# Pool per-layer sums over all 128 partitions, with one logits tile per layer feeding the first top layer

A Trainium2 kernel in raw Bass, reviewed for correctness before it was run.

## The reference

~~~python
import numpy as np
import jax
import jax.numpy as jnp
def _softmax(x, axis=-1):
    return jax.nn.softmax(x, axis=axis)
def _gelu(x):
    return jax.nn.gelu(x, approximate=True)
def _silu(x):
    return jax.nn.silu(x)
def _sigmoid(x):
    return jax.nn.sigmoid(x)
def _layernorm(x, axis=-1, eps=1e-05):
    m = jnp.mean(x, axis=axis, keepdims=True)
    v = jnp.var(x, axis=axis, keepdims=True)
    return (x - m) / jnp.sqrt(v + eps)
def _scatter_add(tgt, idx, src, axis=0):
    return tgt.at[idx].add(src)
def _segment_sum(src, seg, n):
    return jax.ops.segment_sum(src, seg, n)
kernel_name = 'mk_dlrm_tower_d1_rec_r8_ad3c55'
def setup_inputs(seed: int=0):
    np.random.seed(seed)
    _w = jnp.asarray
    def _rec_inputs():
        import jax
        import jax.numpy as jnp
        _tk = jax.random.key(seed)
        dense_ctx = jax.random.normal(jax.random.fold_in(_tk, 190), (2048, 16), jnp.float32)
        ids = jnp.stack([jax.random.randint(jax.random.fold_in(_tk, 200 + f), (2048,), 0, v, jnp.int32) for f, v in enumerate([125000, 1250, 1250, 1000, 12500, 1250, 1000, 125000, 12500, 1250, 12500, 125000, 125000, 12500, 12500, 1000, 125000, 125000, 12500, 125000, 12500, 1000, 125000, 12500, 1000, 1250, 12500, 1250, 125000, 12500, 1000, 12500, 1250, 1250, 1000, 12500, 125000, 1000, 1000])], axis=1)
        tbl_0 = 0.05 * jax.random.normal(jax.random.fold_in(_tk, 500 + 0), (125000, 16), jnp.float32)
        tbl_1 = 0.05 * jax.random.normal(jax.random.fold_in(_tk, 500 + 1), (1250, 16), jnp.float32)
        tbl_2 = 0.05 * jax.random.normal(jax.random.fold_in(_tk, 500 + 2), (1250, 16), jnp.float32)
        tbl_3 = 0.05 * jax.random.normal(jax.random.fold_in(_tk, 500 + 3), (1000, 16), jnp.float32)
        tbl_4 = 0.05 * jax.random.normal(jax.random.fold_in(_tk, 500 + 4), (12500, 16), jnp.float32)
        tbl_5 = 0.05 * jax.random.normal(jax.random.fold_in(_tk, 500 + 5), (1250, 16), jnp.float32)
        tbl_6 = 0.05 * jax.random.normal(jax.random.fold_in(_tk, 500 + 6), (1000, 16), jnp.float32)
        tbl_7 = 0.05 * jax.random.normal(jax.random.fold_in(_tk, 500 + 7), (125000, 16), jnp.float32)
        tbl_8 = 0.05 * jax.random.normal(jax.random.fold_in(_tk, 500 + 8), (12500, 16), jnp.float32)
        tbl_9 = 0.05 * jax.random.normal(jax.random.fold_in(_tk, 500 + 9), (1250, 16), jnp.float32)
        tbl_10 = 0.05 * jax.random.normal(jax.random.fold_in(_tk, 500 + 10), (12500, 16), jnp.float32)
        tbl_11 = 0.05 * jax.random.normal(jax.random.fold_in(_tk, 500 + 11), (125000, 16), jnp.float32)
        tbl_12 = 0.05 * jax.random.normal(jax.random.fold_in(_tk, 500 + 12), (125000, 16), jnp.float32)
        tbl_13 = 0.05 * jax.random.normal(jax.random.fold_in(_tk, 500 + 13), (12500, 16), jnp.float32)
        tbl_14 = 0.05 * jax.random.normal(jax.random.fold_in(_tk, 500 + 14), (12500, 16), jnp.float32)
        tbl_15 = 0.05 * jax.random.normal(jax.random.fold_in(_tk, 500 + 15), (1000, 16), jnp.float32)
        tbl_16 = 0.05 * jax.random.normal(jax.random.fold_in(_tk, 500 + 16), (125000, 16), jnp.float32)
        tbl_17 = 0.05 * jax.random.normal(jax.random.fold_in(_tk, 500 + 17), (125000, 16), jnp.float32)
        tbl_18 = 0.05 * jax.random.normal(jax.random.fold_in(_tk, 500 + 18), (12500, 16), jnp.float32)
        tbl_19 = 0.05 * jax.random.normal(jax.random.fold_in(_tk, 500 + 19), (125000, 16), jnp.float32)
        tbl_20 = 0.05 * jax.random.normal(jax.random.fold_in(_tk, 500 + 20), (12500, 16), jnp.float32)
        tbl_21 = 0.05 * jax.random.normal(jax.random.fold_in(_tk, 500 + 21), (1000, 16), jnp.float32)
        tbl_22 = 0.05 * jax.random.normal(jax.random.fold_in(_tk, 500 + 22), (125000, 16), jnp.float32)
        tbl_23 = 0.05 * jax.random.normal(jax.random.fold_in(_tk, 500 + 23), (12500, 16), jnp.float32)
        tbl_24 = 0.05 * jax.random.normal(jax.random.fold_in(_tk, 500 + 24), (1000, 16), jnp.float32)
        tbl_25 = 0.05 * jax.random.normal(jax.random.fold_in(_tk, 500 + 25), (1250, 16), jnp.float32)
        tbl_26 = 0.05 * jax.random.normal(jax.random.fold_in(_tk, 500 + 26), (12500, 16), jnp.float32)
        tbl_27 = 0.05 * jax.random.normal(jax.random.fold_in(_tk, 500 + 27), (1250, 16), jnp.float32)
        tbl_28 = 0.05 * jax.random.normal(jax.random.fold_in(_tk, 500 + 28), (125000, 16), jnp.float32)
        tbl_29 = 0.05 * jax.random.normal(jax.random.fold_in(_tk, 500 + 29), (12500, 16), jnp.float32)
        tbl_30 = 0.05 * jax.random.normal(jax.random.fold_in(_tk, 500 + 30), (1000, 16), jnp.float32)
        tbl_31 = 0.05 * jax.random.normal(jax.random.fold_in(_tk, 500 + 31), (12500, 16), jnp.float32)
        tbl_32 = 0.05 * jax.random.normal(jax.random.fold_in(_tk, 500 + 32), (1250, 16), jnp.float32)
        tbl_33 = 0.05 * jax.random.normal(jax.random.fold_in(_tk, 500 + 33), (1250, 16), jnp.float32)
        tbl_34 = 0.05 * jax.random.normal(jax.random.fold_in(_tk, 500 + 34), (1000, 16), jnp.float32)
        tbl_35 = 0.05 * jax.random.normal(jax.random.fold_in(_tk, 500 + 35), (12500, 16), jnp.float32)
        tbl_36 = 0.05 * jax.random.normal(jax.random.fold_in(_tk, 500 + 36), (125000, 16), jnp.float32)
        tbl_37 = 0.05 * jax.random.normal(jax.random.fold_in(_tk, 500 + 37), (1000, 16), jnp.float32)
        tbl_38 = 0.05 * jax.random.normal(jax.random.fold_in(_tk, 500 + 38), (1000, 16), jnp.float32)
        _rk = jax.random.fold_in(_tk, 7)
        W_top1 = 0.0606339 * jax.random.normal(jax.random.fold_in(_tk, 801), (272, 512), jnp.float32)
        W_top2 = 0.0441942 * jax.random.normal(jax.random.fold_in(_tk, 802), (512, 256), jnp.float32)
        W_top3 = 0.0625 * jax.random.normal(jax.random.fold_in(_tk, 803), (256, 1), jnp.float32)
        b_top1 = jnp.zeros((512,), jnp.float32)
        b_top2 = jnp.zeros((256,), jnp.float32)
        return (dense_ctx, ids, tbl_0, tbl_1, tbl_2, tbl_3, tbl_4, tbl_5, tbl_6, tbl_7, tbl_8, tbl_9, tbl_10, tbl_11, tbl_12, tbl_13, tbl_14, tbl_15, tbl_16, tbl_17, tbl_18, tbl_19, tbl_20, tbl_21, tbl_22, tbl_23, tbl_24, tbl_25, tbl_26, tbl_27, tbl_28, tbl_29, tbl_30, tbl_31, tbl_32, tbl_33, tbl_34, tbl_35, tbl_36, tbl_37, tbl_38, W_top1, b_top1, W_top2, b_top2, W_top3)
    dense_ctx, ids, tbl_0, tbl_1, tbl_2, tbl_3, tbl_4, tbl_5, tbl_6, tbl_7, tbl_8, tbl_9, tbl_10, tbl_11, tbl_12, tbl_13, tbl_14, tbl_15, tbl_16, tbl_17, tbl_18, tbl_19, tbl_20, tbl_21, tbl_22, tbl_23, tbl_24, tbl_25, tbl_26, tbl_27, tbl_28, tbl_29, tbl_30, tbl_31, tbl_32, tbl_33, tbl_34, tbl_35, tbl_36, tbl_37, tbl_38, W_top1, b_top1, W_top2, b_top2, W_top3 = _rec_inputs()
    def _L0_rec_setup():
        import jax, jax.numpy as jnp
        import numpy as np
        B, F0, D = (256, 39, 16)
        LAYER_SIZES = [128, 128, 128]
        key = jax.random.key(seed)
        ks = jax.random.split(key, 1 + 2 * len(LAYER_SIZES))
        inputs = jax.random.normal(ks[0], (B, F0, D), dtype=jnp.float32)
        out = {'inputs': inputs}
        field_nums = [F0]
        for i, size in enumerate(LAYER_SIZES):
            fk = field_nums[-1]
            fan_in = F0 * fk
            scale = np.sqrt(2.0 / (fan_in + size)).astype(np.float32)
            out[f'w{i}'] = jax.random.normal(ks[1 + 2 * i], (F0, fk, size), dtype=jnp.float32) * scale
            out[f'b{i}'] = jnp.zeros((size,), dtype=jnp.float32)
            field_nums.append(size // 2)
        return out
    _L0_rec_all = _L0_rec_setup()
    _L0_rec_in = {k: v for k, v in _L0_rec_all.items() if k in ('w0', 'w1', 'w2', 'b0', 'b1', 'b2')}
    del _L0_rec_all
    return {'dense_ctx': dense_ctx, 'ids': ids, 'tbl_0': tbl_0, 'tbl_1': tbl_1, 'tbl_2': tbl_2, 'tbl_3': tbl_3, 'tbl_4': tbl_4, 'tbl_5': tbl_5, 'tbl_6': tbl_6, 'tbl_7': tbl_7, 'tbl_8': tbl_8, 'tbl_9': tbl_9, 'tbl_10': tbl_10, 'tbl_11': tbl_11, 'tbl_12': tbl_12, 'tbl_13': tbl_13, 'tbl_14': tbl_14, 'tbl_15': tbl_15, 'tbl_16': tbl_16, 'tbl_17': tbl_17, 'tbl_18': tbl_18, 'tbl_19': tbl_19, 'tbl_20': tbl_20, 'tbl_21': tbl_21, 'tbl_22': tbl_22, 'tbl_23': tbl_23, 'tbl_24': tbl_24, 'tbl_25': tbl_25, 'tbl_26': tbl_26, 'tbl_27': tbl_27, 'tbl_28': tbl_28, 'tbl_29': tbl_29, 'tbl_30': tbl_30, 'tbl_31': tbl_31, 'tbl_32': tbl_32, 'tbl_33': tbl_33, 'tbl_34': tbl_34, 'tbl_35': tbl_35, 'tbl_36': tbl_36, 'tbl_37': tbl_37, 'tbl_38': tbl_38, 'W_top1': W_top1, 'b_top1': b_top1, 'W_top2': W_top2, 'b_top2': b_top2, 'W_top3': W_top3, 'L0_rec_w0': _L0_rec_in['w0'], 'L0_rec_w1': _L0_rec_in['w1'], 'L0_rec_w2': _L0_rec_in['w2'], 'L0_rec_b0': _L0_rec_in['b0'], 'L0_rec_b1': _L0_rec_in['b1'], 'L0_rec_b2': _L0_rec_in['b2']}
def reference(dense_ctx, ids, tbl_0, tbl_1, tbl_2, tbl_3, tbl_4, tbl_5, tbl_6, tbl_7, tbl_8, tbl_9, tbl_10, tbl_11, tbl_12, tbl_13, tbl_14, tbl_15, tbl_16, tbl_17, tbl_18, tbl_19, tbl_20, tbl_21, tbl_22, tbl_23, tbl_24, tbl_25, tbl_26, tbl_27, tbl_28, tbl_29, tbl_30, tbl_31, tbl_32, tbl_33, tbl_34, tbl_35, tbl_36, tbl_37, tbl_38, W_top1, b_top1, W_top2, b_top2, W_top3, L0_rec_w0, L0_rec_w1, L0_rec_w2, L0_rec_b0, L0_rec_b1, L0_rec_b2):
    import jax
    import jax.numpy as jnp
    def _L0_rec_ref(inputs, w0, w1, w2, b0, b1, b2):
        import jax, jax.numpy as jnp
        import numpy as np
        B, F0, D = (256, 39, 16)
        LAYER_SIZES = [128, 128, 128]
        x0 = inputs
        xk = inputs
        params = [(w0, b0), (w1, b1), (w2, b2)]
        n_layers = len(params)
        direct = []
        for idx, (W, b) in enumerate(params):
            z = jnp.einsum('bhd,bkd,hks->bsd', x0, xk, W) + b[None, :, None]
            z = jax.nn.relu(z)
            if idx != n_layers - 1:
                half = z.shape[1] // 2
                xk = z[:, :half, :]
                direct.append(z[:, half:, :])
            else:
                direct.append(z)
        logit = jnp.sum(jnp.concatenate(direct, axis=1), axis=-1)
        return logit
    e = jnp.stack([tbl_0[ids[:, 0]], tbl_1[ids[:, 1]], tbl_2[ids[:, 2]], tbl_3[ids[:, 3]], tbl_4[ids[:, 4]], tbl_5[ids[:, 5]], tbl_6[ids[:, 6]], tbl_7[ids[:, 7]], tbl_8[ids[:, 8]], tbl_9[ids[:, 9]], tbl_10[ids[:, 10]], tbl_11[ids[:, 11]], tbl_12[ids[:, 12]], tbl_13[ids[:, 13]], tbl_14[ids[:, 14]], tbl_15[ids[:, 15]], tbl_16[ids[:, 16]], tbl_17[ids[:, 17]], tbl_18[ids[:, 18]], tbl_19[ids[:, 19]], tbl_20[ids[:, 20]], tbl_21[ids[:, 21]], tbl_22[ids[:, 22]], tbl_23[ids[:, 23]], tbl_24[ids[:, 24]], tbl_25[ids[:, 25]], tbl_26[ids[:, 26]], tbl_27[ids[:, 27]], tbl_28[ids[:, 28]], tbl_29[ids[:, 29]], tbl_30[ids[:, 30]], tbl_31[ids[:, 31]], tbl_32[ids[:, 32]], tbl_33[ids[:, 33]], tbl_34[ids[:, 34]], tbl_35[ids[:, 35]], tbl_36[ids[:, 36]], tbl_37[ids[:, 37]], tbl_38[ids[:, 38]]], axis=1)
    z = _L0_rec_ref(e, L0_rec_w0, L0_rec_w1, L0_rec_w2, L0_rec_b0, L0_rec_b1, L0_rec_b2)
    z = z.reshape(z.shape[0], -1)
    h = jnp.concatenate([z, dense_ctx], axis=1)
    h = jnp.maximum(h @ W_top1 + b_top1, 0.0)
    h = jnp.maximum(h @ W_top2 + b_top2, 0.0)
    y = h @ W_top3
    return y
_drawn_inputs = setup_inputs
def setup_inputs(seed=0):
    import zlib
    import numpy as np
    out = dict(_drawn_inputs(seed))
    spreads = {'b_top1': (0.0, 2.0),
     'b_top2': (0.0, 2.0),
     'L0_rec_b0': (0.0, 0.345),
     'L0_rec_b1': (0.0, 0.517),
     'L0_rec_b2': (0.0, 0.8)}
    factors = {'tbl_0': 8.0,
     'tbl_1': 8.0,
     'tbl_2': 8.0,
     'tbl_3': 8.0,
     'tbl_4': 8.0,
     'tbl_5': 8.0,
     'tbl_6': 8.0,
     'tbl_7': 8.0,
     'tbl_8': 8.0,
     'tbl_9': 8.0,
     'tbl_10': 8.0,
     'tbl_11': 8.0,
     'tbl_12': 8.0,
     'tbl_13': 8.0,
     'tbl_14': 8.0,
     'tbl_15': 8.0,
     'tbl_16': 8.0,
     'tbl_17': 8.0,
     'tbl_18': 8.0,
     'tbl_19': 8.0,
     'tbl_20': 8.0,
     'tbl_21': 8.0,
     'tbl_22': 8.0,
     'tbl_23': 8.0,
     'tbl_24': 8.0,
     'tbl_25': 8.0,
     'tbl_26': 8.0,
     'tbl_27': 8.0,
     'tbl_28': 8.0,
     'tbl_29': 8.0,
     'tbl_30': 8.0,
     'tbl_31': 8.0,
     'tbl_32': 8.0,
     'tbl_33': 8.0,
     'tbl_34': 8.0,
     'tbl_35': 8.0,
     'tbl_36': 8.0,
     'tbl_37': 8.0,
     'tbl_38': 8.0,
     'L0_rec_w0': 8.0,
     'L0_rec_w1': 6.137,
     'L0_rec_w2': 4.692,
     'dense_ctx': 8.0}
    for name, (base, spread) in spreads.items():
        noise = np.random.default_rng([zlib.crc32(name.encode()), seed]).standard_normal(out[name].shape)
        drawn = base * np.exp(spread * noise) if base else spread * noise
        out[name] = jnp.asarray(drawn.astype(out[name].dtype))
    for name, factor in factors.items():
        out[name] = (out[name] * factor).astype(out[name].dtype)
    return out
~~~

## The kernel before

This version failed with a data race:

~~~text
RaceCondition: Serialization hazard (Pool instruction with Q7 core 4 reading SBUF partitions 64-79 then Pool instruction with Q7 core 0 reading SBUF partitions 64-79): the earlier instruction completes at semaphore $107 >= 1040 and engine Pool has only waited for $107 >= 624 when the current instruction issues; two Q7 cores both reading, or both writing, the same 16 SBUF partitions at the same time can corrupt data and hang the Pool engine (seen on trn2 hardware). Make the Pool engine wait for the earlier instruction's completion before it issues the current one.
Earlier instruction:
I-350 :  PL DMACopy out=[dt.float32@emb_set+400:[[624, 128], [1, 16]]] in=[dt.float32@in_tbl_25_set:[[16, 1250], [1, 16]], dt.int32@ids_sb_set+25:[[39, 128], [1, 1]], R[Pool_last_index_348]] queue=qPoolDynamic mode=Copy oob_is_err=True cce_op=AluOpType.bypass single_packet=False ant_dge_precooked=False  update:S[gathered]+=16
Current instruction:
I-353 :  PL TensorTensor wait:S[summed]>=2 out=[dt.float32@half_sum_set+16384:[[256, 64], [1, 256]]] in=[dt.float32@r1_set+32768:[[512, 64], [1, 256]], dt.float32@r1_set+33024:[[512, 64], [1, 256]]] op=AluOpType.add  update:S[halved]++1
~~~

~~~python
from contextlib import ExitStack
import concourse.bass as bass
from concourse import mybir
FP32 = mybir.dt.float32
FP32R = mybir.dt.float32r
I32 = mybir.dt.int32
ALU = mybir.AluOpType
ACT = mybir.ActivationFunctionType
B, F0, D = 2048, 39, 16
S = 128
HALF = S // 2
U1, U2, DENSE = 512, 256, 16
BT = B // 128
DQ = 4
SLOTS = BT * D // DQ
C = DQ * 128
HG, KG = 5, 4
NB0 = 7
STEPS = 20
PER_IT = 4 * STEPS
RING = 4
LAG = 3
CHUNKS = [(0, 0, 2, 2), (0, 2, 2, 2), (0, 4, 2, 2), (0, 6, 1, 1)]
for _layer in (1, 2):
    for _kg in range(KG):
        CHUNKS += [(_layer, _kg * HG, 3, 2), (_layer, _kg * HG + 3, 2, 1)]
LAST = {0: 3, 1: 11, 2: 19}
FIRST = {0: 0, 1: 4, 2: 12}
SPLIT_HG = (0, 1, 3)
FULL_HG = (2, 4)
MAX_SPLIT = 2
SUM_STEP = {0: LAST[0] + LAG + 1, 1: LAST[1] + LAG + 1, 2: LAST[2] + LAG + 1 - STEPS}
GATHERS = F0 // 3
SIDE_FIRST = 4
N_X = 1 + HG + 1
def pool_split(q, j):
    layer, _, _, ns = CHUNKS[j % STEPS]
    if layer == 0:
        return 1 if ns == 2 else 0
    if q == 3:
        return 1
    return 1 if ns == 1 or j % 4 == 0 else 0
def has_chunk(t):
    g, layer = t // STEPS, CHUNKS[t % STEPS][0]
    return t >= 0 and layer <= g < SLOTS + layer
def chunks(t):
    return sum(has_chunk(s) for s in range(t + 1))
def pool_subs(t):
    return sum(has_chunk(s) and pool_split(s // STEPS % 4, s % STEPS) > 0 for s in range(t + 1))
def dve_subs(t):
    return sum(has_chunk(s) and CHUNKS[s % STEPS][3] > pool_split(s // STEPS % 4, s % STEPS)
               for s in range(t + 1))
def column_of(t, layer):
    g, j = t // STEPS, t % STEPS
    if t < 0 or j != SUM_STEP[layer]:
        return None
    c = g - layer - (1 if layer == 2 else 0)
    return c if 0 <= c < SLOTS else None
def sums(t):
    return sum(column_of(s, layer) is not None for s in range(t + 1) for layer in range(3))
def later_sums(t):
    return sum((column_of(s, layer) or 0) % 4 > 0 for s in range(t + 1) for layer in range(3))
def lows(t):
    return sum(column_of(s, layer) is not None for s in range(t + 1) for layer in range(2))
def side_use(t):
    g, j = t // STEPS, t % STEPS
    if t < 0:
        return None
    if g + 1 < SLOTS and SIDE_FIRST <= j < SIDE_FIRST + N_X:
        return ("x", j - SIDE_FIRST)
    if g % 4 == 2 and 1 <= g // 4 <= BT and j in (13, 15, 17):
        return ("top", (j - 13) // 2)
    return None
def sides(t):
    return N_X + sum(side_use(s) is not None for s in range(t + 1))
TOP_DONE = 2 * STEPS + 17
N_LOADS = 5 + 4 + 6
_known = {}
def count(events, it, j):
    def at(n):
        key = (events, n, j)
        if key not in _known:
            _known[key] = events(PER_IT * n + j)
        return _known[key]
    if isinstance(it, int):
        return at(it)
    each = at(2) - at(1)
    assert all(at(n) == at(1) + (n - 1) * each for n in range(2, BT - 1))
    return it * each + (at(1) - each)
def wait(engine, sem, value):
    if not isinstance(value, int) or value > 0:
        engine.wait_ge(sem, value)
def build(nc, ids, tables, dense_t, w0a, w0b, w1, w2, biases, wt1, wt1d, wt2, wt3, bt1, bt2,
          sel_in, ident_in, out):
    ctx = ExitStack()
    with ctx:
        def sb(name, shape, dt=FP32):
            return ctx.enter_context(nc.sbuf_tensor(name, shape, dt))
        def sem(name):
            return ctx.enter_context(nc.semaphore(name))
        ids_sb = sb("ids_sb", [128, F0], I32)
        emb = sb("emb", [128, F0 * D])
        emb_hl = sb("emb_hl", [128, 2, F0, D], FP32R)
        x_t = sb("x_t", [128, 2, C], FP32R)
        x_rep = sb("x_rep", [128, 4, HG, C])
        x_rep0 = sb("x_rep0", [128, 2, C])
        prod = sb("prod", [128, RING, 3, C])
        prod_h = sb("prod_h", [128, RING, MAX_SPLIT, C], FP32R)
        prod_l = sb("prod_l", [128, RING, MAX_SPLIT, C], FP32R)
        NS = len(SPLIT_HG)
        w0h = sb("w0h", [128, NB0, S], FP32R)
        w0l = sb("w0l", [128, NB0, S], FP32R)
        wh = {n: sb(f"w{n}h", [128, KG, NS, S], FP32R) for n in (1, 2)}
        wl = {n: sb(f"w{n}l", [128, KG, NS, S], FP32R) for n in (1, 2)}
        wf = {n: sb(f"w{n}f", [128, KG, HG - NS, S]) for n in (1, 2)}
        sel = sb("sel", [128, HG + 1 + NB0 + KG, 128], FP32R)
        SEL_X, SEL_ROT, SEL_K = 0, HG + 1, HG + 1 + NB0
        ident = sb("ident", [128, 128])
        bias = sb("bias", [128, 3])
        r = {n: sb(f"r{n}", [128, C]) for n in range(3)}
        xk = {n: sb(f"xk{n}", [128, 2, C], FP32R) for n in range(2)}
        half_sum = sb("half_sum", [128, 2, 128])
        dim_sum = sb("dim_sum", [128, 128])
        acc = {n: sb(f"acc{n}", [128, 128]) for n in range(3)}
        logit01 = sb("logit01", [128, 128])
        logit2 = sb("logit2", [128, 128])
        wt1_sb = sb("wt1_sb", [128, 2, U1])
        wt1d_sb = sb("wt1d_sb", [DENSE, U1])
        wt2_sb = sb("wt2_sb", [128, U1 // 128, U2])
        wt3_sb = sb("wt3_sb", [128, U2 // 128])
        bt1_sb = sb("bt1_sb", [128, U1 // 128])
        bt2_sb = sb("bt2_sb", [128, U2 // 128])
        dense_sb = sb("dense_sb", [DENSE, 128])
        h1 = sb("h1", [128, U1 // 128, 128])
        h2 = sb("h2", [128, U2 // 128, 128])
        y_sb = sb("y_sb", [1, 128])
        z = [ctx.enter_context(nc.psum_tensor(f"z{n}", [128, C], FP32)) for n in range(3)]
        rep = ctx.enter_context(nc.psum_tensor("rep", [128, 4, C], FP32))
        side = ctx.enter_context(nc.psum_tensor("side", [128, C], FP32))
        stage1 = prod[:, 0:2].rearrange("p r t c -> p (r t c)")[:, 0:KG * HG * S]
        stage2 = prod[:, 2:4].rearrange("p r t c -> p (r t c)")[:, 0:KG * HG * S]
        stage = {1: stage1.rearrange("p (k h s) -> p k h s", k=KG, h=HG),
                 2: stage2.rearrange("p (k h s) -> p k h s", k=KG, h=HG)}
        stage0 = x_rep[:, 3].rearrange("p t c -> p (t c)")
        stage0a = stage0[:, 0:NB0 * S]
        stage0b = stage0[:, NB0 * S:2 * NB0 * S]
        stage_sel = x_rep[:, 2].rearrange("p t c -> p (t c)")[:, 0:(SEL_K + KG) * 128]
        consts_in = sem("consts_in")
        weights_in = sem("weights_in")
        sel_ready = sem("sel_ready")
        w0_sum = sem("w0_sum")
        wh_ready = sem("wh_ready")
        wl_ready = sem("wl_ready")
        ids_in = sem("ids_in")
        gathered = sem("gathered")
        emb_h = sem("emb_h")
        emb_l = sem("emb_l")
        dense_in = sem("dense_in")
        selected = sem("selected")
        multiplied = sem("multiplied")
        rounded = sem("rounded")
        low_dve = sem("low_dve")
        low_pool = sem("low_pool")
        contracted = sem("contracted")
        side_ready = sem("side_ready")
        side_read = sem("side_read")
        layer_read = sem("layer_read")
        xk_low = sem("xk_low")
        summed = sem("summed")
        halved = sem("halved")
        quartered = sem("quartered")
        y_out = sem("y_out")
        block = ctx.enter_context(nc.Block())
        def each_iteration(engine, body):
            body(0, range(PER_IT))
            with engine.Fori(1, BT - 1) as it:
                body(it, range(PER_IT))
            body(BT - 1, range(PER_IT))
            body(BT, range(3 * STEPS))
        def absolute(it, j):
            return PER_IT * (it if isinstance(it, int) else 1) + j
        @block.sync
        def _(sp):
            sp.dma_start(ids_sb[:], ids[0:128, :]).then_inc(ids_in, 16)
            sp.dma_start(stage_sel, sel_in).then_inc(consts_in, 16)
            sp.dma_start(ident[:], ident_in).then_inc(consts_in, 16)
            loads = [(stage0a, w0a), (stage0b, w0b),
                     (stage1, w1.rearrange("p k h s -> p (k h s)")), (stage2, w2.rearrange("p k h s -> p (k h s)")),
                     (bias[:], biases)]
            for n, w in ((1, w1), (2, w2)):
                for i, hg in enumerate(FULL_HG):
                    loads.append((wf[n][:, :, i], w[:, :, hg]))
            loads += [(wt1_sb[:], wt1), (wt1d_sb[:], wt1d), (wt2_sb[:], wt2), (wt3_sb[:], wt3),
                      (bt1_sb[:], bt1), (bt2_sb[:], bt2)]
            for dst, src in loads:
                sp.dma_start(dst, src).then_inc(weights_in, 16)
            assert len(loads) == N_LOADS
            def next_ids(it):
                wait(sp, gathered, (it + 1) * (16 * F0))
                sp.dma_start(ids_sb[:], ids[bass.ds((it + 1) * 128, 128), :]).then_inc(ids_in, 16)
            def result(it):
                sp.wait_ge(side_read, count(sides, it, TOP_DONE - PER_IT))
                sp.dma_start(dense_sb[:], dense_t[:, bass.ds((it - 1) * 128, 128)]).then_inc(dense_in, 16)
                sp.wait_ge(side_read, count(sides, it, TOP_DONE))
                sp.dma_start(out[bass.ds(it - 1, 1), :], y_sb[:]).then_inc(y_out, 16)
            next_ids(0)
            with sp.Fori(1, BT - 1) as it:
                next_ids(it)
                result(it)
            result(BT - 1)
            result(BT)
            sp.wait_ge(y_out, 16 * BT)
        @block.gpsimd
        def _(pool):
            def lookup(f):
                nc.gpsimd.indirect_dma_start(
                    emb[:, f * D:(f + 1) * D], None, tables[f],
                    bass.IndirectOffsetOnAxis(ids_sb[:, f:f + 1], 0)).then_inc(gathered, 16)
            def low_part(it, j):
                t = absolute(it, j)
                q = t // STEPS % 4
                if not (has_chunk(t) and pool_split(q, j % STEPS)):
                    return
                n = CHUNKS[j % STEPS][3] - 1
                pool.wait_ge(rounded, count(chunks, it, j))
                nc.gpsimd.tensor_tensor(prod_l[:, j % RING, n], prod[:, j % RING, n],
                                        prod_h[:, j % RING, n].bitcast(FP32), ALU.subtract).then_inc(low_pool, 1)
            def add_up(it, j, layer):
                t = absolute(it, j)
                c = column_of(t, layer)
                if c is None:
                    return
                p = {0: slice(0, HALF), 1: slice(HALF, S), 2: slice(0, S)}[layer]
                logits = logit2 if layer == 2 else logit01
                turn = count(sums, it, j)
                pool.wait_ge(layer_read, turn)
                wait(pool, summed, turn - 1)
                nc.gpsimd.tensor_tensor(half_sum[p].rearrange("p a b -> p (a b)"), r[layer][p, 0:256],
                                        r[layer][p, 256:512], ALU.add).then_inc(halved, 1)
                pool.wait_ge(halved, turn)
                if c % 4 == 0:
                    nc.gpsimd.tensor_tensor(acc[layer][p], half_sum[p, 0], half_sum[p, 1], ALU.add).then_inc(summed, 1)
                    return
                nc.gpsimd.tensor_tensor(dim_sum[p], half_sum[p, 0], half_sum[p, 1], ALU.add).then_inc(quartered, 1)
                pool.wait_ge(quartered, count(later_sums, it, j))
                if c % 4 < 3:
                    ins = nc.gpsimd.tensor_tensor(acc[layer][p], acc[layer][p], dim_sum[p], ALU.add)
                else:
                    wait(pool, side_read, count(sides, it, TOP_DONE - (0 if layer == 0 else PER_IT)))
                    ins = nc.gpsimd.tensor_tensor(logits[p], acc[layer][p], dim_sum[p], ALU.add)
                ins.then_inc(summed, 1)
            def body(it, steps):
                for j in steps:
                    q, k = j // STEPS, j % STEPS
                    look_up = q < 3 and k < GATHERS and (not isinstance(it, int) or it < BT - 1)
                    if j == 0 and look_up:
                        pool.wait_ge(ids_in, (it + 2) * 16)
                        pool.wait_ge(emb_l, it + 1)
                    low_part(it, j)
                    if look_up:
                        lookup(q * GATHERS + k)
                    for layer in range(3):
                        add_up(it, j, layer)
            pool.wait_ge(ids_in, 16)
            for f in range(F0):
                lookup(f)
            each_iteration(pool, body)
        @block.scalar
        def _(act):
            def split_lookups(n):
                act.wait_ge(gathered, n * (16 * F0))
                nc.scalar.activation(emb_hl[:, 0].rearrange("p f d -> p (f d)"), emb[:], ACT.Copy).then_inc(emb_h, 1)
            def x_side(g, n, sides_done):
                act.wait_ge(side_ready, sides_done)
                if n == 0:
                    ins = nc.scalar.activation(x_t[0:2 * F0, g % 2], side[0:2 * F0, :], ACT.Copy)
                elif n <= HG:
                    ins = nc.scalar.activation(x_rep[:, g % 4, n - 1], side[:], ACT.Copy)
                else:
                    ins = nc.scalar.activation(x_rep0[:, g % 2], side[:], ACT.Copy)
                ins.then_inc(side_read, 1)
            def top_side(it, n, sides_done):
                act.wait_ge(side_ready, sides_done)
                if n == 0:
                    for m in range(U1 // 128):
                        ins = nc.scalar.activation(h1[:, m], side[:, m * 128:(m + 1) * 128], ACT.Relu,
                                                   bias=bt1_sb[:, m:m + 1])
                elif n == 1:
                    for m in range(U2 // 128):
                        ins = nc.scalar.activation(h2[:, m], side[:, m * 128:(m + 1) * 128], ACT.Relu,
                                                   bias=bt2_sb[:, m:m + 1])
                else:
                    wait(act, y_out, (it - 1) * 16)
                    ins = nc.scalar.activation(y_sb[:], side[0:1, 0:128], ACT.Copy)
                ins.then_inc(side_read, 1)
            def read_layer(it, j, layer):
                t = absolute(it, j)
                c = column_of(t, layer)
                if c is None:
                    return
                act.wait_ge(contracted, count(chunks, it, j - LAG - 1))
                wait(act, summed, count(sums, it, j - STEPS))
                if layer < 2:
                    wait(act, xk_low, count(lows, it, j - STEPS))
                ins = nc.scalar.activation(r[layer][:], z[layer][:], ACT.Relu, bias=bias[:, layer:layer + 1])
                if layer < 2:
                    p = slice(HALF, S) if layer == 0 else slice(0, HALF)
                    ins = nc.scalar.activation(xk[layer][p, c % 2], z[layer][p, :], ACT.Relu,
                                               bias=bias[p, layer:layer + 1])
                ins.then_inc(layer_read, 1)
            def body(it, steps):
                for j in steps:
                    t = absolute(it, j)
                    g = t // STEPS
                    if j == 3 * STEPS + 1 and (not isinstance(it, int) or it < BT - 1):
                        split_lookups(it + 2)
                    for layer in range(3):
                        read_layer(it, j, layer)
                    use = side_use(t)
                    if use and use[0] == "x":
                        x_side(g + 1, use[1], count(sides, it, j))
                    elif use:
                        top_side(it, use[1], count(sides, it, j))
                    if has_chunk(t):
                        ns = CHUNKS[j % STEPS][3]
                        act.wait_ge(multiplied, count(chunks, it, j))
                        nc.scalar.activation(prod_h[:, j % RING, 0:ns], prod[:, j % RING, 0:ns],
                                             ACT.Copy).then_inc(rounded, 1)
            act.wait_ge(w0_sum, 1)
            nc.scalar.activation(w0h[:].rearrange("p t s -> p (t s)"), stage0a, ACT.Copy).then_inc(wh_ready, 1)
            act.wait_ge(weights_in, 16 * N_LOADS)
            for n in (1, 2):
                for i, hg in enumerate(SPLIT_HG):
                    ins = nc.scalar.activation(wh[n][:, :, i], stage[n][:, :, hg], ACT.Copy)
                ins.then_inc(wh_ready, 1)
            split_lookups(1)
            for n in range(N_X):
                x_side(0, n, n + 1)
            each_iteration(act, body)
        @block.vector
        def _(dve):
            def split_lookups(n):
                dve.wait_ge(emb_h, n)
                nc.vector.tensor_tensor(emb_hl[:, 1].rearrange("p f d -> p (f d)"), emb[:],
                                        emb_hl[:, 0].rearrange("p f d -> p (f d)").bitcast(FP32),
                                        ALU.subtract).then_inc(emb_l, 1)
            def multiply(it, j):
                t = absolute(it, j)
                if not has_chunk(t):
                    return
                g, (layer, first, n, _) = t // STEPS, CHUNKS[j % STEPS]
                dst = prod[:, j % RING, 0:n]
                if layer == 0 and first == 0:
                    dve.wait_ge(side_read, count(sides, it, j - j % STEPS - 1))
                if layer == 0:
                    bank = first % 4
                    a = x_rep0[:, g % 2].unsqueeze(1).to_broadcast([128, n, C])
                    b = rep[:, bank:bank + n]
                else:
                    kg, hg = first // HG, first % HG
                    a = x_rep[:, (g - layer) % 4, hg:hg + n]
                    b = rep[:, kg].unsqueeze(1).to_broadcast([128, n, C])
                wait(dve, contracted, count(chunks, it, j - RING))
                dve.wait_ge(selected, count(chunks, it, j))
                nc.vector.tensor_tensor(dst, a, b, ALU.mult).then_inc(multiplied, 1)
            def low_part(it, j):
                t = absolute(it, j)
                if not has_chunk(t):
                    return
                ns = CHUNKS[j % STEPS][3]
                n = ns - pool_split(t // STEPS % 4, j % STEPS)
                if n == 0:
                    return
                dve.wait_ge(rounded, count(chunks, it, j))
                nc.vector.tensor_tensor(prod_l[:, j % RING, 0:n], prod[:, j % RING, 0:n],
                                        prod_h[:, j % RING, 0:n].bitcast(FP32), ALU.subtract).then_inc(low_dve, 1)
            def xk_low_part(it, j, layer):
                t = absolute(it, j)
                c = column_of(t, layer)
                if c is None:
                    return
                hi, lo = (slice(HALF, S), slice(0, HALF)) if layer == 0 else (slice(0, HALF), slice(HALF, S))
                dve.wait_ge(layer_read, count(sums, it, j))
                nc.vector.tensor_tensor(xk[layer][lo, c % 2], r[layer][hi], xk[layer][hi, c % 2].bitcast(FP32),
                                        ALU.subtract).then_inc(xk_low, 1)
            def body(it, steps):
                for j in steps:
                    multiply(it, j)
                    low_part(it, j - 1)
                    for layer in range(2):
                        xk_low_part(it, j, layer)
                    if j == 3 * STEPS + 2 and (not isinstance(it, int) or it < BT - 1):
                        split_lookups(it + 2)
            dve.wait_ge(consts_in, 32)
            nc.vector.tensor_copy(sel[:].rearrange("p t s -> p (t s)"), stage_sel).then_inc(sel_ready, 1)
            dve.wait_ge(weights_in, 16 * N_LOADS)
            nc.vector.tensor_tensor(stage0a, stage0a, stage0b, ALU.add).then_inc(w0_sum, 1)
            dve.wait_ge(w0_sum, 1)
            dve.wait_ge(wh_ready, 1)
            nc.vector.tensor_tensor(w0l[:].rearrange("p t s -> p (t s)"), stage0a,
                                    w0h[:].rearrange("p t s -> p (t s)").bitcast(FP32),
                                    ALU.subtract).then_inc(wl_ready, 1)
            for n in (1, 2):
                dve.wait_ge(wh_ready, n + 1)
                for i, hg in enumerate(SPLIT_HG):
                    ins = nc.vector.tensor_tensor(wl[n][:, :, i], stage[n][:, :, hg], wh[n][:, :, i].bitcast(FP32),
                                                  ALU.subtract)
                ins.then_inc(wl_ready, 1)
            split_lookups(1)
            dve.wait_ge(wl_ready, 3)
            each_iteration(dve, body)
        @block.tensor
        def _(pe):
            def x_side(g, n, sides_done):
                pe.wait_ge(side_read, sides_done - 1)
                if n == 0:
                    for i in range(DQ):
                        d = g % 4 * DQ + i
                        ins = nc.tensor.transpose(side[0:2 * F0, i * 128:(i + 1) * 128],
                                                  emb_hl[:, :, :, d].rearrange("p a f -> p (a f)").bitcast(FP32),
                                                  ident[:])
                else:
                    ins = nc.tensor.matmul(side[:], sel[0:2 * F0, SEL_X + n - 1], x_t[0:2 * F0, g % 2],
                                           start=True, stop=True)
                ins.then_inc(side_ready, 1)
            def top_side(it, n, sides_done):
                pe.wait_ge(side_read, sides_done - 1)
                if n == 0:
                    pe.wait_ge(dense_in, it * 16)
                    pe.wait_ge(summed, count(sums, it, 2 * STEPS + 12))
                    for m in range(U1 // 128):
                        o, cols = side[:, m * 128:(m + 1) * 128], slice(m * 128, (m + 1) * 128)
                        nc.tensor.matmul(o, wt1_sb[:, 0, cols], logit01[:], start=True, stop=False)
                        nc.tensor.matmul(o, wt1_sb[:, 1, cols], logit2[:], start=False, stop=False)
                        ins = nc.tensor.matmul(o, wt1d_sb[:, cols], dense_sb[:], start=False, stop=True)
                elif n == 1:
                    for m in range(U2 // 128):
                        for k in range(U1 // 128):
                            ins = nc.tensor.matmul(side[:, m * 128:(m + 1) * 128],
                                                   wt2_sb[:, k, m * 128:(m + 1) * 128], h1[:, k],
                                                   start=(k == 0), stop=(k == U1 // 128 - 1))
                else:
                    for k in range(U2 // 128):
                        ins = nc.tensor.matmul(side[0:1, 0:128], wt3_sb[:, k:k + 1], h2[:, k],
                                               start=(k == 0), stop=(k == U2 // 128 - 1))
                ins.then_inc(side_ready, 1)
            def select(it, j):
                t = absolute(it, j)
                if not has_chunk(t):
                    return
                g, (layer, first, n, _) = t // STEPS, CHUNKS[j % STEPS]
                if layer == 0:
                    if first == 0:
                        pe.wait_ge(side_read, count(sides, it, j - 1))
                    wait(pe, multiplied, count(chunks, it, j - 2))
                    for i in range(n):
                        ins = nc.tensor.matmul(rep[:, (first + i) % 4], sel[0:2 * F0, SEL_ROT + first + i],
                                               x_t[0:2 * F0, g % 2], start=True, stop=True)
                    ins.then_inc(selected, 1)
                elif first % HG == 0:
                    kg = first // HG
                    if kg == 0:
                        pe.wait_ge(xk_low, count(lows, it, j - j % STEPS - 1))
                    wait(pe, multiplied, count(chunks, it, j - 2))
                    nc.tensor.matmul(rep[:, kg], sel[:, SEL_K + kg], xk[layer - 1][:, (g - layer) % 2],
                                     start=True, stop=True).then_inc(selected, 2)
            def contract(it, j):
                t = absolute(it, j)
                if not has_chunk(t):
                    return
                layer, first, n, ns = CHUNKS[j % STEPS]
                k, place = j % STEPS, j % RING
                begin, end = k == FIRST[layer], k == LAST[layer]
                acc_z = z[layer][:]
                if begin:
                    wait(pe, layer_read, count(sums, it, j - k + SUM_STEP[layer] - (0 if layer == 2 else STEPS)))
                pe.wait_ge(multiplied, count(chunks, it, j))
                kg, hg = first // HG, first % HG
                for i in range(ns, n):
                    nc.tensor.matmul(acc_z, wf[layer][:, kg, FULL_HG.index(hg + i)], prod[:, place, i],
                                     start=begin and i == ns, stop=False)
                begin = begin and n == ns
                pe.wait_ge(rounded, count(chunks, it, j))
                if layer == 0:
                    w_high = [w0h[:, first + i] for i in range(ns)]
                    w_low = [w0l[:, first + i] for i in range(ns)]
                else:
                    w_high = [wh[layer][:, kg, SPLIT_HG.index(hg + i)] for i in range(ns)]
                    w_low = [wl[layer][:, kg, SPLIT_HG.index(hg + i)] for i in range(ns)]
                for i in range(ns):
                    nc.tensor.matmul(acc_z, w_high[i], prod_h[:, place, i], start=begin and i == 0, stop=False)
                    nc.tensor.matmul(acc_z, w_low[i], prod_h[:, place, i], start=False, stop=False)
                np_ = pool_split(t // STEPS % 4, k)
                if ns > np_:
                    pe.wait_ge(low_dve, count(dve_subs, it, j))
                for i in range(ns):
                    if np_ and i == ns - 1:
                        pe.wait_ge(low_pool, count(pool_subs, it, j))
                    ins = nc.tensor.matmul(acc_z, w_high[i], prod_l[:, place, i], start=False,
                                           stop=end and i == ns - 1)
                ins.then_inc(contracted, 1)
            def body(it, steps):
                for j in steps:
                    t = absolute(it, j)
                    select(it, j)
                    use = side_use(t)
                    if use and use[0] == "x":
                        if j == 3 * STEPS + SIDE_FIRST:
                            pe.wait_ge(emb_l, it + 2)
                        x_side(t // STEPS + 1, use[1], count(sides, it, j))
                    elif use:
                        top_side(it, use[1], count(sides, it, j))
                    contract(it, j - LAG)
            pe.wait_ge(consts_in, 32)
            pe.wait_ge(sel_ready, 1)
            pe.wait_ge(emb_l, 1)
            for n in range(N_X):
                if n == 0:
                    for i in range(DQ):
                        ins = nc.tensor.transpose(side[0:2 * F0, i * 128:(i + 1) * 128],
                                                  emb_hl[:, :, :, i].rearrange("p a f -> p (a f)").bitcast(FP32),
                                                  ident[:])
                    ins.then_inc(side_ready, 1)
                else:
                    x_side(0, n, n + 1)
            pe.wait_ge(weights_in, 16 * N_LOADS)
            pe.wait_ge(wl_ready, 3)
            each_iteration(pe, body)
def kernel(**inputs):
    import numpy as np
    import concourse.bacc as bacc
    from concourse.bass_utils import run_bass_kernel_spmd
    def a(name):
        return np.asarray(inputs[name])
    order0 = np.concatenate([np.arange(HALF, S), np.arange(0, HALF)])
    w0 = a("L0_rec_w0")[:, :, order0]
    w0a = np.zeros((128, NB0, S), w0.dtype)
    w0b = np.zeros((128, NB0, S), w0.dtype)
    n_sel = HG + 1 + NB0 + KG
    sel = np.zeros((128, n_sel, 128), np.float32)
    for tile in range(NB0):
        for jj in range(3):
            delta = 3 * tile + jj
            for h in range(F0):
                k, p = (h + delta) % F0, jj * F0 + h
                if delta <= F0 // 2:
                    w0a[p, tile] = w0[h, k]
                    if delta:
                        w0b[p, tile] = w0[k, h]
                sel[[k, F0 + k], HG + 1 + tile, p] = 1
                sel[[h, F0 + h], HG, p] = 1
    w12 = []
    for name in ("L0_rec_w1", "L0_rec_w2"):
        w = a(name)
        padded = np.zeros((HG * 8, HALF, S), w.dtype)
        padded[:F0] = w
        w12.append(padded.reshape(HG, 8, KG, 16, S).transpose(3, 1, 2, 0, 4).reshape(128, KG, HG, S))
    for p in range(128):
        for hg in range(HG):
            h = 8 * hg + p % 8
            if h < F0:
                sel[[h, F0 + h], hg, p] = 1
        for kg in range(KG):
            k = 16 * kg + p // 8
            sel[[k, HALF + k], HG + 1 + NB0 + kg, p] = 1
    wt1 = a("W_top1")
    arrays = {
        "ids": a("ids"),
        "dense_t": a("dense_ctx").T,
        "w0a": w0a.reshape(128, -1), "w0b": w0b.reshape(128, -1), "w1": w12[0], "w2": w12[1],
        "biases": np.stack([a("L0_rec_b0")[order0], a("L0_rec_b1"), a("L0_rec_b2")], axis=1),
        "wt1": wt1[:2 * S].reshape(2, 128, U1).transpose(1, 0, 2),
        "wt1d": wt1[2 * S:],
        "wt2": a("W_top2").reshape(U1 // 128, 128, U2).transpose(1, 0, 2),
        "wt3": a("W_top3")[:, 0].reshape(U2 // 128, 128).T,
        "bt1": a("b_top1").reshape(U1 // 128, 128).T,
        "bt2": a("b_top2").reshape(U2 // 128, 128).T,
        "sel": sel.reshape(128, -1),
        "ident": np.eye(128, dtype=np.float32),
    }
    arrays.update({f"tbl_{f}": a(f"tbl_{f}") for f in range(F0)})
    arrays = {k: np.ascontiguousarray(v) for k, v in arrays.items()}
    nc = bacc.Bacc("TRN2", target_bir_lowering=False, num_devices=1)
    t = {k: nc.dram_tensor(f"in_{k}", v.shape, mybir.dt.from_np(v.dtype), kind="ExternalInput").ap()
         for k, v in arrays.items()}
    out = nc.dram_tensor("out", (BT, 128), FP32, kind="ExternalOutput").ap()
    build(nc, t["ids"], [t[f"tbl_{f}"] for f in range(F0)], t["dense_t"], t["w0a"], t["w0b"], t["w1"], t["w2"],
          t["biases"], t["wt1"], t["wt1d"], t["wt2"], t["wt3"], t["bt1"], t["bt2"], t["sel"], t["ident"], out)
    r = run_bass_kernel_spmd(nc, [{f"in_{k}": v for k, v in arrays.items()}], core_ids=[0])
    return r.results[0]["out"].reshape(B, 1)
~~~

## The change

The reported hazard came from Pool adds that started at partition 64, where Q7 core 0 handled partitions that core 4 serves in the in-flight gathers. Every add in `add_up` now covers all 128 partitions, so core k always works on partitions 16k to 16k+15. Each layer gets its own `logits[n]` tile, because a full-width add would overwrite the other layer's half of a shared tile. The first top-layer product then takes `logits[2]` whole, partitions 0–63 of `logits[0]`, and partitions 64–127 of `logits[1]`.

~~~diff
--- before.py
+++ after.py
@@ -121,10 +121,9 @@
         xk = {n: sb(f"xk{n}", [128, 2, C], FP32R) for n in range(2)}
         half_sum = sb("half_sum", [128, 2, 128])
         dim_sum = sb("dim_sum", [128, 128])
         acc = {n: sb(f"acc{n}", [128, 128]) for n in range(3)}
-        logit01 = sb("logit01", [128, 128])
-        logit2 = sb("logit2", [128, 128])
+        logits = {n: sb(f"logits{n}", [128, 128]) for n in range(3)}
         wt1_sb = sb("wt1_sb", [128, 2, U1])
         wt1d_sb = sb("wt1d_sb", [DENSE, U1])
         wt2_sb = sb("wt2_sb", [128, U1 // 128, U2])
         wt3_sb = sb("wt3_sb", [128, U2 // 128])
@@ -229,26 +228,24 @@
                 t = absolute(it, j)
                 c = column_of(t, layer)
                 if c is None:
                     return
-                p = {0: slice(0, HALF), 1: slice(HALF, S), 2: slice(0, S)}[layer]
-                logits = logit2 if layer == 2 else logit01
                 turn = count(sums, it, j)
                 pool.wait_ge(layer_read, turn)
                 wait(pool, summed, turn - 1)
-                nc.gpsimd.tensor_tensor(half_sum[p].rearrange("p a b -> p (a b)"), r[layer][p, 0:256],
-                                        r[layer][p, 256:512], ALU.add).then_inc(halved, 1)
+                nc.gpsimd.tensor_tensor(half_sum[:].rearrange("p a b -> p (a b)"), r[layer][:, 0:256],
+                                        r[layer][:, 256:512], ALU.add).then_inc(halved, 1)
                 pool.wait_ge(halved, turn)
                 if c % 4 == 0:
-                    nc.gpsimd.tensor_tensor(acc[layer][p], half_sum[p, 0], half_sum[p, 1], ALU.add).then_inc(summed, 1)
-                    return
-                nc.gpsimd.tensor_tensor(dim_sum[p], half_sum[p, 0], half_sum[p, 1], ALU.add).then_inc(quartered, 1)
+                    nc.gpsimd.tensor_tensor(acc[layer][:], half_sum[:, 0], half_sum[:, 1], ALU.add).then_inc(summed, 1)
+                    return
+                nc.gpsimd.tensor_tensor(dim_sum[:], half_sum[:, 0], half_sum[:, 1], ALU.add).then_inc(quartered, 1)
                 pool.wait_ge(quartered, count(later_sums, it, j))
                 if c % 4 < 3:
-                    ins = nc.gpsimd.tensor_tensor(acc[layer][p], acc[layer][p], dim_sum[p], ALU.add)
+                    ins = nc.gpsimd.tensor_tensor(acc[layer][:], acc[layer][:], dim_sum[:], ALU.add)
                 else:
                     wait(pool, side_read, count(sides, it, TOP_DONE - (0 if layer == 0 else PER_IT)))
-                    ins = nc.gpsimd.tensor_tensor(logits[p], acc[layer][p], dim_sum[p], ALU.add)
+                    ins = nc.gpsimd.tensor_tensor(logits[layer][:], acc[layer][:], dim_sum[:], ALU.add)
                 ins.then_inc(summed, 1)
             def body(it, steps):
                 for j in steps:
                     q, k = j // STEPS, j % STEPS
@@ -429,10 +426,11 @@
                     pe.wait_ge(dense_in, it * 16)
                     pe.wait_ge(summed, count(sums, it, 2 * STEPS + 12))
                     for m in range(U1 // 128):
                         o, cols = side[:, m * 128:(m + 1) * 128], slice(m * 128, (m + 1) * 128)
-                        nc.tensor.matmul(o, wt1_sb[:, 0, cols], logit01[:], start=True, stop=False)
-                        nc.tensor.matmul(o, wt1_sb[:, 1, cols], logit2[:], start=False, stop=False)
+                        nc.tensor.matmul(o, wt1_sb[:, 1, cols], logits[2][:], start=True, stop=False)
+                        for n, p in ((0, slice(0, HALF)), (1, slice(HALF, S))):
+                            nc.tensor.matmul(o, wt1_sb[p, 0, cols], logits[n][p], start=False, stop=False)
                         ins = nc.tensor.matmul(o, wt1d_sb[:, cols], dense_sb[:], start=False, stop=True)
                 elif n == 1:
                     for m in range(U2 // 128):
                         for k in range(U1 // 128):
~~~

## The check

The check is the build for the chip, then a run in the instruction-level simulator with its race detector on. The run must end, and the outputs must be finite and agree with the reference within bounds. The ways it can end:

A. it passes
B. a data race: two accesses to the same memory (SBUF, PSUM or DRAM) that nothing orders, a PSUM bank conflict among them
C. a semaphore race: a wait that different increments can meet, or an increment or clear that is not ordered with a wait and can change what the wait sees
D. deadlock or hang: instructions wait on each other for ever, whether the build finds the cycle, the simulator stops, or the run times out
E. NaN or inf turns up in an output or on the way
F. wrong values: finite, but they differ from the reference by more than the check allows
G. a read of memory that was never written or still holds another tile's data, or an access out of bounds
H. the build refuses the kernel: no space, an operand or instruction that the hardware rules do not allow, or a check of the builder such as low-precision accumulation
I. the chip stops the program with an error

## The review, before the run

**Pool hazard.** All Pool tensor instructions now span 128 partitions: `half_sum[:]`, `dim_sum[:]`, `acc[layer][:]`, `logits[layer][:]` and the `prod_l` subtracts. The gathers read `ids_sb[:, f:f+1]` on 128 partitions. No core touches another core's 16 partitions, so the reported pair is closed.

**Data in the extra halves.** ACT writes `r[layer][:]` in full, so the wider reads are initialised. `acc[layer][:]` is fully written when `c % 4 == 0`. Only the useful halves reach the matmuls. The `order0` permutation puts layer 0's direct channels at 0–63, and layer 1's are at 64–127, which matches `wt1_sb[p, 0, cols]`.

**Reuse of Pool buffers.** `wait(pool, summed, turn - 1)` orders reuse of `half_sum`, `dim_sum` and `acc`. `halved` rises once per sum, matching `turn`. `quartered` rises once per sum with `c % 4 > 0`, matching `later_sums`. ACT rewrites `r` only after `summed` reaches the count for `j - STEPS`. DVE's read of `r` is covered by `xk_low`.

**Logits.** Final writes for one batch tile fall at step 67 of its iteration (layer 0), then at steps 15 and 43 of the next (layers 1 and 2). PE reads at step 53 of that next iteration after `pe.wait_ge(summed, count(sums, it, 2 * STEPS + 12))`, which covers all three. The next overwrites wait on `side_read` through `TOP_DONE`: the same iteration's for layer 0, the previous one's for layers 1 and 2. No write can pass the read.

**Deadlock.** At step j Pool finishes `low_part(j)` before waiting for `layer_read`. ACT's read needs `contracted` only through j-4, and `summed` and `xk_low` only for `j - STEPS`, so there is no cycle.

**Space.** SBUF comes to about 192 KiB per partition, under the roughly 208 KiB usable. PSUM is 3 + 4 + 1 = 8 banks, unchanged.

**Rings and banks outside the edit.** `prod` is guarded by `contracted` at j-4 and `rep` by `multiplied` at j-2. `z` is guarded by `layer_read` and `side` by `side_read`. `xk` and `x_rep` are reused in the slot after their last read.

**Least trusted: the new pair of half-height matmuls.** For each of four `m`, PE issues back to back:

- `wt1_sb[:, 1, cols]`, K=128, `start=True`;
- `wt1_sb[0:64, 0, cols]`, K=64, array rows 0–63;
- `wt1_sb[64:128, 0, cols]`, K=64, array rows 64–127;
- `wt1d_sb[:, cols]`, K=16, at row 0.

All four write the same 128 columns of `side`, on all 128 partitions of one bank. The second and third occupy disjoint row groups, so the array can run them concurrently; the fourth is also disjoint from the third.

The Trainium skill's "TensorE: Matmul & The Clock Gate" describes this overlap, with starts about 4 ns apart. Its "PSUM — Partial Sum Buffer" page says different row tiles must not write one bank at the same time and that software must order them. Measured, such writes into one bank and quadrant raise a collision from four fp32 columns up. Here there are 128 columns.

No line orders the pair. `ins.then_inc(side_ready, 1)` follows only the last matmul, and PE waits for nothing between them. Program order does not prevent the overlap.

The old code did not have this. Its K=128 matmuls shared rows with every neighbour, and the K=16 one overlapped rows 0–31 of its predecessor. The old run stopped at the first layer-1 sum, so it never reached `top_side`. The new code first reaches it at iteration 1, step 53. A detector that models Q7 cores may well model row tiles too. If it treats PE as strictly serial, nothing else found here stops the kernel.

A safe form keeps K=128 with zero rows in two weight copies, or puts a semaphore wait on each earlier matmul.

**Numerics.** Summation order changes only by fp32 rounding. The written bits are fine: `start=True` is on the first matmul of each `m`, and groups are sequential.

Chances: A 33%, B 55%, C 2%, D 2%, E 1%, F 2%, G 1%, H 3%, I 1%.

Forecast: B

## The result

The version failed with a data race.

~~~text
PsumBankConflict: PSUM bank conflict (core 0): PE WRITE(side) and the earlier PE WRITE(side) both use PSUM bank 7, partitions 0-31, and nothing orders them: the earlier instruction is PE instruction #748 and engine PE is only synchronized with PE instructions through #730. PSUM collision: two Tensor Engine matmuls from different row tiles (stationary operands at SBUF partitions 0 and 64, tiling mode 64x128) write the same PSUM bank quadrant (partitions 0-127 and 0-127) without ordering. The PE array runs different row tiles of one tiling mode concurrently; on trn2 this is NRT error 1004 (PSUM_COLLISION) at 4 or more fp32 columns per matmul and silently wrong sums at 1-2 columns. Order the two with a semaphore wait, or put them on different banks. (neuron-cc's scheduler fences such pairs, in a pass concourse does not run; Tile serializes the accesses to each PSUM bank.)
Prior Instruction I-5329 :  PE Matmult out=[dt.float32@side_set:[[512, 128], [1, 128]]] in=[dt.float32@logits0_set:[[128, 64], [1, 128]], dt.float32@wt1_sb_set:[[1024, 64], [1, 128]]] start_tensor_calc=False stop_tensor_calc=False tile_size=(64, 128) tile_position=(0, 0) 
Current Instruction I-5330 :  PE Matmult out=[dt.float32@side_set:[[512, 128], [1, 128]]] in=[dt.float32@logits1_set+8192:[[128, 64], [1, 128]], dt.float32@wt1_sb_set+65536:[[1024, 64], [1, 128]]] start_tensor_calc=False stop_tensor_calc=False tile_size=(64, 128) tile_position=(64, 0) 
~~~

## The repair

A later version passed the same check. Against the failing version:

~~~diff
--- before.py
+++ after.py
@@ -123,7 +123,7 @@
         dim_sum = sb("dim_sum", [128, 128])
         acc = {n: sb(f"acc{n}", [128, 128]) for n in range(3)}
         logits = {n: sb(f"logits{n}", [128, 128]) for n in range(3)}
-        wt1_sb = sb("wt1_sb", [128, 2, U1])
+        wt1_sb = sb("wt1_sb", [128, 3, U1])
         wt1d_sb = sb("wt1d_sb", [DENSE, U1])
         wt2_sb = sb("wt2_sb", [128, U1 // 128, U2])
         wt3_sb = sb("wt3_sb", [128, U2 // 128])
@@ -427,9 +427,8 @@
                     pe.wait_ge(summed, count(sums, it, 2 * STEPS + 12))
                     for m in range(U1 // 128):
                         o, cols = side[:, m * 128:(m + 1) * 128], slice(m * 128, (m + 1) * 128)
-                        nc.tensor.matmul(o, wt1_sb[:, 1, cols], logits[2][:], start=True, stop=False)
-                        for n, p in ((0, slice(0, HALF)), (1, slice(HALF, S))):
-                            nc.tensor.matmul(o, wt1_sb[p, 0, cols], logits[n][p], start=False, stop=False)
+                        for n in range(3):
+                            nc.tensor.matmul(o, wt1_sb[:, n, cols], logits[n][:], start=(n == 0), stop=False)
                         ins = nc.tensor.matmul(o, wt1d_sb[:, cols], dense_sb[:], start=False, stop=True)
                 elif n == 1:
                     for m in range(U2 // 128):
@@ -562,12 +561,16 @@
             k = 16 * kg + p // 8
             sel[[k, HALF + k], HG + 1 + NB0 + kg, p] = 1
     wt1 = a("W_top1")
+    wt1_layers = np.zeros((128, 3, U1), wt1.dtype)
+    wt1_layers[:HALF, 0] = wt1[:HALF]
+    wt1_layers[HALF:, 1] = wt1[HALF:S]
+    wt1_layers[:, 2] = wt1[S:2 * S]
     arrays = {
         "ids": a("ids"),
         "dense_t": a("dense_ctx").T,
         "w0a": w0a.reshape(128, -1), "w0b": w0b.reshape(128, -1), "w1": w12[0], "w2": w12[1],
         "biases": np.stack([a("L0_rec_b0")[order0], a("L0_rec_b1"), a("L0_rec_b2")], axis=1),
-        "wt1": wt1[:2 * S].reshape(2, 128, U1).transpose(1, 0, 2),
+        "wt1": wt1_layers,
         "wt1d": wt1[2 * S:],
         "wt2": a("W_top2").reshape(U1 // 128, 128, U2).transpose(1, 0, 2),
         "wt3": a("W_top3")[:, 0].reshape(U2 // 128, 128).T,
~~~

## Which parts matter

Each of these was run through the same check:

- only the part of the repair at lines 126 to 126 (from `wt1_sb = sb("wt1_sb", [128, 2, U1])`) of the failing version: was refused by the build ("AssertionError: in_.size() = 131072, out.size() = 196608 in_.shape = (128, 2, 512), out.shape = (128, 3, 512) /   line 585, in kernel: build(nc, t["ids"], [t[f"tbl_{f}"] for f in range(F0)], t["dense_t"], t["w0a"], t["w0b"], t["w1"], t["w2"], /   line 181, in build: @block.sync")
- only the part of the repair at lines 430 to 432 (from `nc.tensor.matmul(o, wt1_sb[:, 1, cols], logits[2][:], start=True, stop`) of the failing version: was refused by the build ("IndexError: index 2 for dimension 1 is out of range [0, 2) for [128, 2, 512]. Note bass does not support negative indexing. /   line 525, in _: each_iteration(pe, body) /   line 176, in each_iteration: body(it, range(PER_IT))")
- only the part of the repair at lines 565 to 565 (from `arrays = {`) of the failing version: failed with a data race, as before
- the repair without its part at lines 126 to 126 (from `wt1_sb = sb("wt1_sb", [128, 2, U1])`) of the failing version: was refused by the build ("AssertionError: in_.size() = 196608, out.size() = 131072 in_.shape = (128, 3, 512), out.shape = (128, 2, 512) /   line 588, in kernel: build(nc, t["ids"], [t[f"tbl_{f}"] for f in range(F0)], t["dense_t"], t["w0a"], t["w0b"], t["w1"], t["w2"], /   line 181, in build: @block.sync")
- the repair without its part at lines 430 to 432 (from `nc.tensor.matmul(o, wt1_sb[:, 1, cols], logits[2][:], start=True, stop`) of the failing version: failed with a data race, as before
- the repair without its part at lines 570 to 570 (from `"wt1": wt1[:2 * S].reshape(2, 128, U1).transpose(1, 0, 2),`) of the failing version: was refused by the build ("AssertionError: in_.size() = 131072, out.size() = 196608 in_.shape = (128, 2, 512), out.shape = (128, 3, 512) /   line 588, in kernel: build(nc, t["ids"], [t[f"tbl_{f}"] for f in range(F0)], t["dense_t"], t["w0a"], t["w0b"], t["w1"], t["w2"], /   line 181, in build: @block.sync")

## Why

**The fault.** The new loop in `top_side` splits one product in two by partition:

`for n, p in ((0, slice(0, HALF)), (1, slice(HALF, S))):`
`nc.tensor.matmul(o, wt1_sb[p, 0, cols], logits[n][p], start=False, stop=False)`

`HALF` is 64. The first matmul has stationary rows at SBUF partitions 0–63, the second at 64–127. The tool prints them as `tile_size=(64, 128) tile_position=(0, 0)` and `tile_position=(64, 0)`. These are two row tiles of one tiling mode, and the array may run them together.

Both write the same `o`, which is 128 columns of `side` on all 128 partitions, in PSUM bank 7.

The offsets identify the pair. `wt1_sb` has 2 × 512 = 1024 elements per partition, so `wt1_sb_set+65536` is partition 64, column 0. `logits1` has 128 per partition, so `logits1_set+8192` is partition 64 too. The other matmul has no offset, and neither output has one. This is the pair for `m` = 0.

**Missing order.** Between the two matmuls there is neither an increment nor a wait. `ins.then_inc(side_ready, 1)` hangs only on the last matmul of the whole `n == 0` branch. The message agrees: the earlier write is PE instruction #748, and PE is synchronized only through #730. Program order on PE does not count as order between different row tiles of one tiling mode that write the same PSUM bank and quadrant.

The version before had no such pair. It used `logit01[:]` and `logit2[:]` at full height, with K=128. Giving each layer its own `logits` tile led to the half-height reads, since only one half of `logits[0]` and of `logits[1]` is wanted.

**What the repair does.** The curing lines are the matmul lines:

`for n in range(3):`
`nc.tensor.matmul(o, wt1_sb[:, n, cols], logits[n][:], start=(n == 0), stop=False)`

Every one of the three now uses all 128 rows, so there are no longer two row tiles that could run side by side. This removes the overlap itself and does not merely quiet the check.

The unwanted halves of `logits[0]` and `logits[1]` are cancelled by zero rows in `wt1_layers`. Those halves hold sums of relu outputs that were really computed, so multiplying them by zero is harmless.

The other parts serve this one. `wt1_sb` grows to three slots because the first 128 weight rows are now spread over two slots, each half zero, and layer 2's rows move to the third; `"wt1": wt1_layers` supplies the matching shape. The runs show the division of work:

- The repair without the matmul lines failed with the same race.
- The host array `wt1_layers` built alone failed with the same race.
- The matmul lines alone were refused with an index out of range.
- Without the tile's new size, or without the new `"wt1"` entry, the build refused on a size mismatch.

So the matmul lines need the new tile size and the new `"wt1"` entry to build, and each run that built without the matmul lines kept the race. Putting layer 0 first in place of layer 2 moves `start`; by itself it would leave the two half-height matmuls in place, though it was not run apart.

The Pool edits in `add_up` take no part in the conflict itself, though the separate `logits` tiles follow from them. They stay as they were in the passing version, and no Pool hazard was reported again.

**What stays open.** The message offers two other remedies, a semaphore wait between the two matmuls or different banks; both are not run here. Nothing shows whether the K=16 matmul with `wt1d_sb` would have been reported against the half-height one at row 64. That pair is gone, and the K=16 matmul after a K=128 one passes.

## On a chip

Harm is to be expected: the Trainium skill's "PSUM — Partial Sum Buffer" page reports that two TensorE writes from different row tiles of one tiling mode into one bank and quadrant raise error 1004 at four or more fp32 columns per matmul, and these write 128. The tool message says the same; this kernel was not run on a chip.

## The review in hindsight

The forecast was right, and it named the pair that the tool reported. The deciding step was to set out each matmul's K and its array rows: "K=64, array rows 0–63" against "K=64, array rows 64–127". It then asked what stands between them: "No line orders the pair."

Two checks made this firm. The review counted where the increment sits, on the last matmul only. It also compared with the old code, whose K=128 matmuls shared rows with every neighbour, which explains why the earlier version lacked the pair.

The first of its two proposed forms, "keeps K=128 with zero rows in two weight copies", is the one that passed; the semaphore wait was not run. Its clearance of the Pool adds held too: they are unchanged in the passing version.

The 33% on A rested on whether the checker treats PE as serial, which the kernel's code could not show.

## What to carry to other kernels

When a change slices a matmul's operands by partition, write down each matmul's first row and K, and look at neighbours that write the same PSUM bank. Two that sit in different row tiles of one tiling mode may run together, so program order on the Tensor engine does not protect an accumulation that is split over such row tiles. The form that passed here keeps the full K and puts zero rows in the weights; check that the operand rows which meet those zeros hold written, finite values, since zero times NaN is NaN. A semaphore wait or separate banks are the remedies that the tool names. A fix for one engine's partition rule can move the split to another engine, so follow the changed tiles to every reader.
